# A change to a kernel

A Trainium2 kernel in raw Bass. Each change is traced through the code before it is run; then its result is given, and at the end why.

## The inputs

From the reference program:

~~~python
kernel_name = 'mk_lm_tower_d1_tok_ids1024_r4_df337a'
~~~

The reference program's inputs, by name, type and shape:

~~~text
x: int32 [8, 512]
L0_tok_weight: float32 [8000, 256]
L0_attn_w_aq: float32 [256, 8, 128]
L0_attn_w_ak: float32 [256, 8, 128]
L0_attn_w_av: float32 [256, 8, 128]
L0_attn_w_ao: float32 [8, 128, 256]
L0_ffn_Wr: float32 [256, 8]
L0_ffn_W1: float32 [8, 256, 1024]
L0_ffn_b1: float32 [8, 1024]
L0_ffn_W2: float32 [8, 1024, 256]
L0_ffn_b2: float32 [8, 256]
~~~

## The kernel

This version passes the check below. Parts that the changes do not touch are left out, as marked.

~~~python
import concourse.bass as bass
from concourse import mybir
from concourse.alu_op_type import AluOpType as ALU
from contextlib import ExitStack
F32 = mybir.dt.float32
F32R = mybir.dt.float32r
BF16 = mybir.dt.bfloat16
I32 = mybir.dt.int32
ACT = mybir.ActivationFunctionType
AX = mybir.AxisListType
P = 128
B, T, M = 8, 512, 256
H, D = 8, 128
VOCAB = 8000
N = B * T
TB = T // P
KT = M // P
NB = N // P
E, DI, TOPK = 8, 1024, 1024
EPS = 1e-5
EARLY = 2
ROWS = [(3, 0, 0, 0), (2, 1, 0, 512), (1, 0, 0, 896), (0, 0, 256, 1152)]
P_COL = {ib: col for ib, _, _, col in ROWS}
ROW_AT = {ib: k for k, (ib, _, _, _) in enumerate(ROWS)}
P_COLS = sum((ib + 1) * P for ib in range(TB))
PT_COL = {0: 0, 1: 512, 2: 896, 3: 1152}
# ... lines 27 to 33 stand in the diff
            return ctx.enter_context(nc.sbuf_tensor(name, shape, dt))
        def sem(name):
            return ctx.enter_context(nc.semaphore(name))
        w_qkv = {k: [sb(f"w{k}_{p}", [P, KT, H * D], F32R) for p in ("hi", "lo")] for k in "qkv"}
# ... lines 38 to 52 left out
        xT = [sb(f"xT_{p}", [P, KT, T], F32R) for p in ("hi", "lo")]
# ... lines 54 to 58 left out
        first_low = sb("first_low", [P, P])
# ... lines 60 to 67 left out
        bank = [ctx.enter_context(nc.psum_tensor(f"bank{i}", [P, 512], F32)) for i in range(8)]
# ... lines 69 to 81 left out
        def after(eng, name, count):
            if isinstance(count, int) and count <= 0:
                return
            eng.wait_ge(s[name], count)
# ... lines 86 to 99 left out
        def _(sp):
# ... lines 101 to 131 left out
        def _(pool):
# ... lines 133 to 159 left out
            def norm(b, h, ks):
                alone(pool)
                for k in ks:
                    ib, _, _, col = ROWS[k]
# ... lines 164 to 166 left out
            def add(b, h, x):
# ... lines 168 to 211 left out
        def _(act):
            def hi_of(out, in_, name):
                nc.scalar.activation(out, in_, ACT.Copy).then_inc(s[name], 1)
# ... lines 215 to 255 left out
            def early_logits(g):
                after(act, "early_logits", g + 1)
                nc.scalar.activation(early_lT[g], early_ps[g][0:E, :], ACT.Copy)\
                    .then_inc(s["early_done"], 1)
# ... lines 260 to 269 left out
            def normalise2(b):
# ... lines 271 to 273 left out
                for tb in range(TB):
                    scaled(x2[:, b * TB + tb, :], h2[:, tb, :], rstd2, shift2, tb)\
                        .then_inc(s["x2_ready"], 1)
# ... lines 277 to 287 left out
            def body(b, slots, ok):
                for h in slots:
                    n = b * H + h
                    live = ok(h) and h < H
                    if live:
                        swap(b, h)
                    if h == 5 and not (isinstance(b, int) and b == 0):
# ... lines 295 to 300 stand in the diff
                        early_copy(1)
                    if ok(h - 3):
                        after(act, "o_done", n - 3 + 1)
                        after(act, "out_done", n - 3)
                        hi_of(oT[0][:], o_ps[:], "o_hi")
# ... lines 306 to 331 left out
        def _(dve):
            def low_of(out, in_, hi, name):
                nc.vector.tensor_tensor(out, in_, hi.bitcast(F32), ALU.subtract)\
                    .then_inc(s[name], 1)
# ... lines 336 to 394 left out
            def first_row_low(b, h):
                _, bk, pc, _ = ROWS[3]
# ... lines 397 to 432 left out
            def side_work(b, h, more, half):
                blocks = range(2 * half, 2 * half + 2)
# ... lines 435 to 454 left out
            def body(b, slots, ok):
                for h in slots:
# ... lines 457 to 504 left out
                        early_copy(0)
                    if ok(h - 2):
                        t_low(b, h - 2, 1)
                        t_low(b, h - 2, 2)
# ... lines 509 to 514 stand in the diff
        def _(pe):
            PARTS = [(0, 0), (0, 1), (1, 0)]
            def products(out, pairs, start=True, stop=True):
                todo = [(l[i], r[j]) for l, r in pairs for i, j in PARTS]
                for c, (l, r) in enumerate(todo):
# ... lines 520 to 544 left out
            def values(b, h, i):
# ... lines 546 to 548 left out
                products(proj_ps[i][:], [([t[:, kt, jb * P:(jb + 1) * P] for t in xT],
                                          [w[:, kt, g * 512:(g + 1) * 512] for w in w_qkv["v"]])
                                         for kt in range(KT)]).then_inc(s["v_proj"], 1)
            def scores(b, h, ks):
                n = b * H + h
                for k in ks:
                    ib, bk, pc, _ = ROWS[k]
# ... lines 556 to 567 left out
            def turn(b, h, f):
                n = b * H + h
                after(pe, "o_lo" if f == 1 else "t_lo", n if f == 1 else 3 * n + f // 2)
                for c, (jb, ib) in enumerate(T_FILLS[f][0]):
                    col = P_COL[ib] + jb * P
                    last = nc.tensor.transpose(t_ps[f][:, c * P:(c + 1) * P],
                                               prob[:, h % 2, col:col + P], ident[:])
                last.then_inc(s["t_done"], 1)
# ... lines 576 to 630 left out
            def body(b, slots, ok):
                for h in slots:
# ... lines 633 to 675 left out
                    if ok(h - 2):
                        turn(b, h - 2, 2)
            batches(pe, body)
LIST_A = 32
CH = TOPK // P
# ... lines 681 to 687 stand in the diff
            return ctx.enter_context(nc.sbuf_tensor(name, shape, dt))
        def ps(name, shape=(P, 512)):
            return ctx.enter_context(nc.psum_tensor(name, list(shape), F32))
        NG = NB // TB
        EB = NB // 16
        top, total_e = sb("r_top", [P, NB]), sb("r_total", [P, NB])
        logit = sb("r_logit", [P, NB, E])
        stats, mean_var = sb("r_stats", [P, TB, 6]), sb("r_mean_var", [P, TB, 2])
        rstd, neg_half = sb("r_rstd", [P, TB]), sb("r_neg_half", [P, TB])
# ... lines 697 to 709 left out
        DELTAS = [4.0 ** (b // 2 - 1 - r) for b in BITS for r in range(b // 2)]
        ITERATIONS = len(DELTAS)
# ... lines 712 to 745 left out
        raw1, raw2 = sb("raw1", [P, KT, DI]), sb("raw2", [P, DT, M])
        w1 = [[sb(f"w1_{i}{p}", [P, KT, DI], F32R) for p in ("hi", "lo")] for i in range(2)]
        w2 = [[sb(f"w2_{i}{p}", [P, DT, M], F32R) for p in ("hi", "lo")] for i in range(2)]
        b1_rows = sb("b1_rows", [E * DT, P])
        b1 = sb("b1", [P, E * DT])
        b1_e = [sb(f"b1_e{i}", [P, DT]) for i in range(2)]
        b2 = from_x2(E * M).rearrange("p (e m) -> p e m", m=M)
        got = [from_x2(CH * ROW).rearrange("p (c m) -> p c m", m=ROW) for i in range(2)]
        gate = [sb(f"gate{i}", [P, CH]) for i in range(2)]
        xT = [[sb(f"e_xT{i}{p}", [P, KT, TOPK], F32R) for p in ("hi", "lo")] for i in range(2)]
        hid = sb("hid", [P, 2, HALF])
        hT = [sb(f"hT_{p}", [P, 4, HALF], F32R) for p in ("hi", "lo")]
        y = [sb(f"y{i}", [P, TB, M]) for i in range(2)]
# ... lines 759 to 773 stand in the diff
            if isinstance(count, int) and count <= 0:
                return
            eng.wait_ge(s[name], count)
        def alone(eng):
            eng.sem_inc(s["e_apart"], 1)
# ... lines 779 to 782 left out
        def experts(eng, body):
            for e in range(E):
                body(e, e % 2, e + 1 < E, e + 2 < E)
        wide_iota = iota32[:].unsqueeze(1).to_broadcast([P, NB, LIST_A])
        def spread(x, e):
# ... lines 788 to 793 stand in the diff
            return hT[part][:, t % RING, :]
        @block.sync
        def _(sp):
            def load(e):
                after(sp, "w_lo2", 2 * e)
# ... lines 799 to 802 left out
            sp.dma_start(groups_f[:], a["groups"][:, :, :]).then_inc(s["c_in"], 16)
            sp.dma_start(b1_rows[:], a["b1"].rearrange("e (t p) -> (e t) p", p=P))\
                .then_inc(s["c_in"], 16)
            load(0)
# ... lines 807 to 813 stand in the diff
            sp.wait_ge(s["x2_out"], 16 * B)
            sp.dma_start(b2, a["b2"].rearrange("(o e) m -> o e m", o=1).to_broadcast([P, E, M]))\
                .then_inc(s["b2_in"], 16)
            experts(sp, lambda e, i, more, more2: load(e + 1) if more else None)
            for half in range(2):
                sp.wait_ge(s[f"added{half}"], 16 * TB * E)
        @block.gpsimd
        def _(pool):
            nc.gpsimd.memset(neg_half[:], -0.5).then_inc(s["r_const"], 1)
            nc.gpsimd.iota(expert_i[:], [[1, E], [0, P // E]], base=0, channel_multiplier=0)\
                .then_inc(s["c_const"], 1)
            nc.gpsimd.iota(tok_i[:], [[1, 1]], base=0, channel_multiplier=1)\
                .then_inc(s["c_const"], 1)
            pool.wait_ge(s["r_const"], 1)
            pool.wait_ge(s["r_aggr"], 1)
            nc.gpsimd.tensor_scalar(rstd[:], mean_var[:, :, 1], EPS, None, ALU.add)\
                .then_inc(s["r_eps"], 1)
            pool.wait_ge(s["r_eps"], 1)
            nc.gpsimd.tensor_tensor(rstd[:], rstd[:], neg_half[:], ALU.pow)\
                .then_inc(s["r_rstd"], 1)
            nc.gpsimd.iota(iota_i[:], [[1, LIST_A]], base=0, channel_multiplier=0)\
# ... lines 835 to 840 stand in the diff
                for k in range(3):
                    first = (k + 1) * 4.0 ** (bits // 2 - 1)
                    nc.gpsimd.memset(c[:, k:k + 1], first if k < 2 else 1.0 - 2.0 * first)\
                        .then_inc(s["c_const"], 1)
            for r, delta in enumerate(DELTAS):
                nc.gpsimd.memset(move[:, r, 0:2], delta).then_inc(s["c_const"], 1)
                nc.gpsimd.memset(move[:, r, 2:3], -2.0 * delta).then_inc(s["c_const"], 1)
                last = r + 1 in (SWITCH, ITERATIONS)
                change = delta if last else delta - DELTAS[r + 1]
# ... lines 850 to 855 stand in the diff
                after(pool, "gate_ready", e - 1)
                alone(pool)
# ... lines 858 to 864 stand in the diff
                after(pool, "y_b2", 2 * u + 2)
                alone(pool)
                for c in range(TB):
                    nc.gpsimd.tensor_scalar(y[half][:, c, :], y[half][:, c, :],
                                            gate[i][:, TB * half + c:TB * half + c + 1], 1.0,
                                            ALU.mult, ALU.mult).then_inc(s["y_gated"], 1)
# ... lines 871 to 873 left out
                for c in range(TB):
                    after(pool, "y_gated", TB * u + c + 1)
                    alone(pool)
                    pool.indirect_dma_start(a["out"][:, :],
# ... lines 878 to 880 left out
                        .then_inc(s[f"added{half}"], 16)
            pool.wait_ge(s["score_out"], 16)
            pool.wait_ge(s["h2_out"], 16 * B)
            pool.wait_ge(s["x2_out"], 16 * B)
# ... lines 885 to 893 left out
            for c in range(TB):
                pool.wait_ge(s["last_gated"], c + 1)
                alone(pool)
                pool.indirect_dma_start(a["out"][:, :],
# ... lines 898 to 900 left out
                    .then_inc(s["added1"], 16)
        @block.vector
        def _(dve):
            step = [0]
            def chained(ins):
# ... lines 906 to 926 stand in the diff
            for tb in range(TB):
# ... lines 928 to 941 stand in the diff
                    nc.vector.tensor_scalar(own_i[:], tok_i[:], 4, None, ALU.logical_shift_right)
                    nc.vector.tensor_copy(tok_no[:], tok_i[:])
                    chained(nc.vector.tensor_copy(expert_f[:],
                                                  expert_i[:].rearrange("p e j -> p (e j)")))
                    chained(nc.vector.tensor_copy(own_f[:], own_i[:]))
                    chained(nc.vector.tensor_scalar(expert_f[:], expert_f[:], own_f[:, 0:1], None,
                                                    ALU.is_equal))
                    nc.vector.tensor_copy(groups[:, 0, :], expert_f[:])
# ... lines 950 to 977 stand in the diff
            def search_step(ins):
                at[0] += 1
                ins.then_inc(s["s_step"], 1)
            search_step(nc.vector.tensor_scalar(bits_hi[:], bits, 16, None, ALU.logical_shift_right))
            dve.wait_ge(s["s_step"], at[0])
            search_step(nc.vector.tensor_copy(key[:], bits_hi[:]))
            ready = [at[0]]
            def counts(r):
                c = cand_low if r == SWITCH else cand
                dve.wait_ge(s["s_step"], at[0])
# ... lines 988 to 992 left out
                last.then_inc(s["counted"], 1)
                if r == 0:
                    nc.vector.tensor_scalar(bits_lo[:], bits, 0xffff, None, ALU.bitwise_and)\
                        .then_inc(s["low_bits"], 1)
                search_step(nc.vector.tensor_tensor(base3[:], c[:], back[:, r, :], ALU.add))
                dve.wait_ge(s["totalled"], r + 1)
                search_step(nc.vector.tensor_scalar(enough[:], l_ps[:, 0:3], float(TOPK), None,
                                                    ALU.is_ge, ALU.add, accum_out=steps[:]))
                dve.wait_ge(s["s_step"], at[0])
            for r in range(ITERATIONS):
                counts(r)
                if r + 1 in (SWITCH, ITERATIONS):
                    found = chosen_hi if r + 1 == SWITCH else least
                    search_step(nc.vector.tensor_tensor(found[:], steps[:], base3[:, 0:1], ALU.add))
                    dve.wait_ge(s["s_step"], at[0])
                    if r + 1 == SWITCH:
                        dve.wait_ge(s["key_parts"], 2)
                        search_step(nc.vector.tensor_scalar(chosen_hi[:], chosen_hi[:], 65536.0, None,
                                                            ALU.mult))
                        dve.wait_ge(s["s_step"], at[0])
# ... lines 1013 to 1060 left out
            def one_hots(e):
# ... lines 1062 to 1064 left out
                nc.vector.tensor_tensor(hot_b[:, :, 0, :], spread(at_b, e), wide_iota, ALU.is_equal)\
                    .then_inc(s["l_chain"], 1)
                if e == 0:
                    nc.vector.tensor_tensor(hot_a[:], spread(at_a, e), wide_iota, ALU.is_equal)
                dve.wait_ge(s["l_chain"], e * 3 + (chain0 + 1))
# ... lines 1070 to 1072 left out
                nc.vector.tensor_tensor(hot_b[:, :, 2, :], hot_b[:, :, 0, :],
                                        blk_no[:].unsqueeze(2).to_broadcast([P, NB, LIST_A]),
                                        ALU.mult).then_inc(s["hot_ready"], 1)
            def write_list(e, i):
                after(dve, "listed", e + 1)
                nc.vector.tensor_copy(list_tok[:], l_ps[0:LIST_A, 0:LIST_A]).then_inc(s["l_chain"], 1)
                dve.wait_ge(s["l_chain"], e * 3 + (chain0 + 2))
                nc.vector.scalar_tensor_tensor(list_f[:], l_ps[0:LIST_A, LIST_A:2 * LIST_A], float(P),
                                               list_tok[:], ALU.mult, ALU.add)\
                    .then_inc(s["l_chain"], 1)
                dve.wait_ge(s["l_chain"], e * 3 + (chain0 + 3))
# ... lines 1084 to 1087 left out
                last.then_inc(s["tok_ready"], 1)
# ... lines 1089 to 1091 left out
            def split_weights(e, i, which):
                raw, w = ((raw1, w1), (raw2, w2))[which]
                after(dve, "w_hi2", 2 * (e - 1) + which + 1)
                low(w[i][1][:], raw[:], w[i][0][:], "w_lo2")
            def first_bias(e, i):
                after(dve, "b1_ready", e + 1)
                after(dve, "h_hi", STEPS * (e - 1))
                nc.vector.tensor_scalar(b1_e[i][:], b1[:, bass.ds(e * DT, DT)], 1.0, None, ALU.mult)\
# ... lines 1100 to 1106 stand in the diff
                                        1.0, None, ALU.mult).then_inc(s["gate_ready"], 1)
            def xt_low(e, i, f):
                g, kt = divmod(f, 2)
                after(dve, "e_xt_hi", 4 * e + f + 1)
                cols = slice(g * HALF, (g + 1) * HALF)
                src = first_x_ps[kt] if e == 0 and g == 0 else x_ps
                low(xT[i][1][:, kt, cols], src[:], xT[i][0][:, kt, cols], "e_xt_lo")
            def results(e, half):
                u = 2 * e + half
                after(dve, "down_done", DT * (u + 1))
                dve.wait_ge(s["b2_in"], 16)
                after(dve, f"added{half}", 16 * TB * e)
                for k in range(2):
                    nc.vector.tensor_tensor(
# ... lines 1121 to 1123 left out
                        .then_inc(s["y_b2"], 1)
# ... lines 1125 to 1128 left out
            dve.wait_ge(s["placed"], 2)
# ... lines 1130 to 1133 left out
            def body(e, i, more, more2):
                for t in range(STEPS):
                    k = e * STEPS + t
                    if more and t >= 12:
# ... lines 1138 to 1146 stand in the diff
                    if t == LAG and not (isinstance(e, int) and e == 0):
                        results(e - 1, 1)
                    if t == DT + LAG:
                        results(e, 0)
# ... lines 1151 to 1162 left out
            for c in range(TB):
                dve.wait_ge(s["last_down"], c + 1)
                nc.vector.tensor_tensor(y[1][:, c, :], last_ps[c][:, 0:M], b2[:, E - 1, :], ALU.add)\
                    .then_inc(s["last_b2"], 1)
                dve.wait_ge(s["last_b2"], c + 1)
                nc.vector.tensor_scalar(y[1][:, c, :], y[1][:, c, :], gate[1][:, TB + c:TB + c + 1], None,
                                        ALU.mult).then_inc(s["last_gated"], 1)
        @block.scalar
        def _(act):
            def hi_of(out, in_, name):
                nc.scalar.activation(out, in_, ACT.Copy).then_inc(s[name], 1)
            def split_weights(e, i, which):
                raw, w = ((raw1, w1), (raw2, w2))[which]
# ... lines 1176 to 1178 left out
            def xt_high(e, i, f):
                g, kt = divmod(f, 2)
                after(act, "e_xt_tr", 4 * e + f + 1)
                after(act, "up_done", STEPS * (e - 1))
                src = first_x_ps[kt] if e == 0 and g == 0 else x_ps
                hi_of(xT[i][0][:, kt, g * HALF:(g + 1) * HALF], src[:], "e_xt_hi")
            def first_high(which, half):
                raw, w = ((raw1, w1), (raw2, w2))[which]
                n = (KT, DT)[which] // 2
                rows = slice(half * n, (half + 1) * n)
                act.wait_ge(s["raw_in"], 32)
# ... lines 1190 to 1200 stand in the diff
                    if u >= EARLY + 2:
                        act.wait_ge(s["r_logits_done"], u - 1)
                    nc.scalar.activation(r_lT[u % 2], r_lT_ps[u % 2], ACT.Copy)\
# ... lines 1204 to 1211 stand in the diff
            for r in range(ITERATIONS):
                c = cand_low if r == SWITCH else cand
                act.wait_ge(s["s_step"], SEARCH_AT[r])
                with nc.allow_low_precision(reason="sums of 256 signs are exact in bfloat16"):
                    nc.scalar.activation(signs[:], key[:], ACT.Sign, bias=c[:, 2:3], scale=2.0,
                                         accum_out=count_act[:, 0:1]).then_inc(s["act_counted"], 1)
                if r == 0:
                    nc.scalar.activation(key_hi[:], bits_hi[:], ACT.Copy, scale=65536.0)\
                        .then_inc(s["key_parts"], 1)
                if r == 1:
                    act.wait_ge(s["low_bits"], 1)
                    nc.scalar.activation(key_lo[:], bits_lo[:], ACT.Copy).then_inc(s["key_parts"], 1)
            nc.scalar.activation(gelu_first[:], neg_half[:, 0:1], ACT.Gelu)
            act.wait_ge(s["l_chain"], 1)
            nc.scalar.activation(hot_b[:, :, 1, :], hot_b[:, :, 0, :], ACT.Copy, scale=tok_no[:, 0:1])\
                .then_inc(s["hot_b0"], 1)
            for f in range(2):
                xt_high(0, 0, f)
            def body(e, i, more, more2):
                after(act, "b1_ready", e + 2)
                for t in range(STEPS):
# ... lines 1233 to 1240 stand in the diff
                    nc.scalar.activation(hid[:, t % 2, :], up_ps[t % 2][:], ACT.Gelu, bias=bias)
                    if e < E - 1 or t < DT + RING:
                        after(act, "down_done", k - (RING - 1))
                    nc.scalar.activation(hT_at(0, e, t), up_ps[t % 2][:], ACT.Gelu,
# ... lines 1245 to 1250 left out
        def _(pe):
            PARTS = [(0, 0), (0, 1), (1, 0)]
            def turn_score():
                for c in range(2):
                    last = nc.tensor.transpose(x_ps[:, c * P:(c + 1) * P],
# ... lines 1256 to 1271 stand in the diff
                                                       ident[:])
                        last.then_inc(s["r_tr"], 1)
                if EARLY < g <= NG:
# ... lines 1275 to 1303 stand in the diff
                for n in range(2):
                    nc.tensor.matmul(l_ps[:, 2:3], groups[:, 2, :], count_act[:, n:n + 1],
# ... lines 1306 to 1317 stand in the diff
            last.then_inc(s["turned"], 1)
            def write_list(e):
                after(pe, "hot_ready", e + 1)
                after(pe, "tok_ready", e)
                for t in range(NB):
                    last = nc.tensor.matmul(l_ps[0:LIST_A, 0:2 * LIST_A], hot_a[:, t, :],
                                            hot_b[:, t, 1:3, :].rearrange("p k b -> p (k b)"),
                                            start=t == 0, stop=t == NB - 1)
# ... lines 1326 to 1340 stand in the diff
                after(pe, "h_hi", k - 1)
                todo = [(w1[i][x][:, kt, dt * P:(dt + 1) * P],
                         xT[i][z][:, kt, half * HALF:(half + 1) * HALF])
                        for kt in range(KT) for x, z in PARTS]
                for c, (l, r) in enumerate(todo):
                    if t == 0 and c == len(PARTS):
                        after(pe, "e_xt_lo", 4 * e + 2)
                    last = nc.tensor.matmul(up_ps[t % 2][:], l, r, start=c == 0,
                                            stop=c == len(todo) - 1)
                last.then_inc(s["up_done"], 1)
            def down(e, i, t):
                k = e * STEPS + t
                half, dt = divmod(t, DT)
# ... lines 1354 to 1356 left out
                for c in range(TB):
                    for n, (x, z) in enumerate(PARTS):
                        last = nc.tensor.matmul(
                            y_ps[half][c // 2][:, (c % 2) * M:(c % 2 + 1) * M],
                            hT[x][:, t % RING, c * P:(c + 1) * P], w2[i][z][:, dt, :],
# ... lines 1362 to 1380 stand in the diff
                        down(e, i, t - LAG)
                    elif not (isinstance(e, int) and e == 0):
                        down(e - 1, 1 - i, STEPS + t - LAG)
                    if more2 and t == (4 if e == 0 else 2):
# ... lines 1385 to 1392 stand in the diff
            for c in range(TB):
                for dt in range(DT):
                    t = DT + dt
                    if c == 0:
# ... lines 1397 to 1402 left out
                last.then_inc(s["last_down"], 1)
def build(nc, a):
    ctx = ExitStack()
    with ctx:
        def sb(name, shape):
            return ctx.enter_context(nc.sbuf_tensor(name, shape, F32))
        score_pair = sb("score_pair", [P, 2 * E * NB])
        score = score_pair[:, 0:E * NB].rearrange("p (e b) -> p e b", e=E)
# ... lines 1411 to 1423 stand in the diff
    import concourse.bacc as bacc
    from concourse.bass_utils import run_bass_kernel_spmd
    half = D // 2
    freqs = np.power(np.float32(10000.0), -np.arange(half, dtype=np.float32) / np.float32(half))
# ... lines 1428 to 1431 left out
    later = i[None, :] > i[:, None]
# ... lines 1433 to 1448 left out
    a["rows"] = nc.dram_tensor("routed_rows", (N, ROW), F32, kind="Internal").ap()
# ... lines 1450 to 1452 left out
~~~

## The check

Each version is built for the chip and then run in the instruction-level simulator with its race detector on. The run must end, and the outputs must be finite and agree with the reference within bounds. A version can fail by a data race, a semaphore race, a deadlock, NaN or inf, wrong values, a read of memory that it has not written, or a refusal by the build. The simulator fills memory that was never written with NaN and refuses most reads of bytes that still belong to an earlier tile.

## Change 1, to the kernel above

~~~diff
--- before.py
+++ after.py
@@ -27,7 +27,7 @@
 T_FILLS = [([(2, 2), (2, 3), (3, 3)], 896), ([(0, 0), (0, 1), (0, 2), (0, 3)], 0),
            ([(1, 1), (1, 2), (1, 3)], 512)]
 V_SLOT = {0: [0, 1], 1: [2], 2: [3], 3: [4], 4: [5], 5: [6], 6: [7], 7: []}
-def build_attention(nc, a, ident, h2, x2, wr, early_lT, shared):
+def build_attention(nc, a, ident, h2, x2, wr, wr_pair, early_lT, shared):
     ctx = ExitStack()
     with ctx:
         def sb(name, shape, dt=F32):
@@ -295,6 +295,9 @@
                         normalise2(b - 1)
                     if len(slots) == H and h == 7:
                         normalise(b + 1)
+                    if h == 10:
+                        act.wait_ge(s["wr_in"], 16)
+                        hi_of(wr_pair[:, :, 0:E], wr[:], "wr_hi")
                     if ok(h - 1):
                         exp(b, h - 1, 0)
                     if h == 9:
@@ -509,6 +512,8 @@
                     if h == 3 and not (isinstance(b, int) and b == 0):
                         aggregate2(b - 1)
                     if h == 10:
+                        after(dve, "wr_hi", 1)
+                        low_of(wr_pair[:, :, E:2 * E], wr[:], wr_pair[:, :, 0:E], "wr_lo")
                         evacuate(b)
             batches(dve, body)
         @block.tensor
@@ -681,7 +686,7 @@
 HALF = 512
 DT = DI // P
 ROW = M + E
-def build_middle(nc, a, ident, h2, x2, wr, early_lT, score, score_rows, shared):
+def build_middle(nc, a, ident, h2, x2, wr_pair, early_lT, score, score_rows, shared):
     ctx = ExitStack()
     with ctx:
         def sb(name, shape, dt=F32):
@@ -759,15 +764,16 @@
         up_ps = [ps("up0"), ps("up1")]
         y_ps = [[ps("y00"), ps("y01")], [ps("y10"), ps("y11")]]
         x_ps, l_ps = ps("x_ps"), ps("l_ps")
-        r_xT = [y[i][:].rearrange("p (k t) m -> p k (t m)", k=KT) for i in range(2)]
-        r_lT = [hid[0:E, i, :] for i in range(2)]
+        r_xT = [[xT[1][part][:, :, i * HALF:(i + 1) * HALF] for part in range(2)] for i in range(2)]
+        r_lT = [hid[0:2 * E, i, :] for i in range(2)]
         r_x_ps = y_ps
-        r_lT_ps = [up_ps[i][0:E, :] for i in range(2)]
-        r_l_ps = l_ps[:, 0:NB * E].rearrange("p (b e) -> p b e", e=E)
-        names = """r_tr r_copy0 r_copy1 r_logitsT r_lT r_logits_done r_step r_exp r_score r_const r_aggr r_eps
-            r_rstd c_in b2_in c_const c_step c_groups s_step counted act_counted key_parts low_bits totalled marked ranked turned b1_tr b1_ready placed hot_b0
+        r_lT_ps = [up_ps[i][0:2 * E, :] for i in range(2)]
+        r_l_ps = [bank[:, 0:2 * TB * E].rearrange("p (b k e) -> p b k e", k=2, e=E) for bank in (l_ps, x_ps)]
+        EARLY_G = 5
+        names = """r_tr r_hi r_low r_logitsT r_lT r_logits_done r_step r_exp r_score r_const r_aggr r_eps
+            r_rstd c_in b2_in c_const c_step c_groups r_joined s_step counted act_counted key_parts low_bits totalled marked ranked turned b1_tr b1_ready placed hot_b0
             w_hi0 raw_in w_hi2 w_lo2 up_done down_done h_hi h_lo e_xt_tr e_xt_hi e_xt_lo hot_ready listed
-            tok_ready rows_in00 rows_in01 rows_in10 rows_in11 gate_ready y_b2 y_gated last_down last_b2 last_gated added0 added1 l_chain e_apart""".split()
+            tok_ready first_in0 first_in1 first_in2 first_in3 rows_in00 rows_in01 rows_in10 rows_in11 gate_ready y_b2 y_gated last_down last_b2 last_gated added0 added1 l_chain e_apart""".split()
         s = {n: ctx.enter_context(nc.semaphore(n)) for n in names} | shared
         block = ctx.enter_context(nc.Block())
         def after(eng, name, count):
@@ -788,6 +794,12 @@
             return x[:, bass.ds(e, 1), :].rearrange("p o b -> p (o b)").unsqueeze(2)\
                 .to_broadcast([P, NB, LIST_A])
         first_x_ps = [x_ps, up_ps[1]]
+        def rows_in(eng, e, half):
+            if e == 0 and half == 0:
+                for c in range(TB):
+                    eng.wait_ge(s[f"first_in{c}"], 16)
+                return
+            eng.wait_ge(s[f"rows_in{half}{e % 2}"], 16 * TB * (e // 2 + (1 if e % 2 or half else 0)))
         def hT_at(part, e, t):
             if e == E - 1 and t >= DT + RING:
                 return xT[0][part][:].rearrange("p k (h n) -> p (k h) n", n=HALF)[:, t - DT - RING, :]
@@ -807,7 +819,7 @@
             sp.wait_ge(s["x2_ready"], NB)
             sp.dma_start(a["rows"].rearrange("(b p) m -> p b m", p=P)[:, NB - TB:NB, 0:M],
                          x2[:, NB - TB:NB, :]).then_inc(s["x2_out"], 16)
-            sp.wait_ge(s["r_score"], 2)
+            sp.wait_ge(s["r_score"], 4)
             sp.dma_start(a["rows"].rearrange("(b p) m -> p b m", p=P)[:, :, M:ROW],
                          score_rows[:]).then_inc(s["score_out"], 16)
             sp.wait_ge(s["r_tr"], 2 * (NG - EARLY))
@@ -835,6 +847,7 @@
                 .then_inc(s["c_const"], 1)
             nc.gpsimd.iota(blk_i[:], [[1, NB]], base=0, channel_multiplier=0)\
                 .then_inc(s["c_const"], 1)
+            pool.wait_ge(s["x2_ready"], NB)
             nc.gpsimd.memset(all_ones[:], 1.0).then_inc(s["c_const"], 1)
             nc.gpsimd.memset(count_act[:, 1:2], 2.0 * P).then_inc(s["c_const"], 1)
             for c, bits in ((cand, BITS[0]), (cand_low, BITS[1])):
@@ -850,6 +863,18 @@
                 for k in range(3):
                     nc.gpsimd.memset(back[:, r, k:k + 1], change * (6.0 if k == 2 else -(k + 1.0)))\
                         .then_inc(s["c_const"], 1)
+            def first_low(which, half):
+                raw, w = ((raw1, w1), (raw2, w2))[which]
+                n = (KT, DT)[which] // 2
+                rows = slice(half * n, (half + 1) * n)
+                pool.wait_ge(s["w_hi0"], 2 * which + half + 1)
+                last = nc.gpsimd.tensor_tensor(w[0][1][:, rows, :], raw[:, rows, :],
+                                               w[0][0][:, rows, :].bitcast(F32), ALU.subtract)
+                if half:
+                    last.then_inc(s["w_lo2"], 1)
+            for which in range(2):
+                for half in range(2):
+                    first_low(which, half)
             def gather(e, i):
                 after(pool, "tok_ready", e + 1)
                 after(pool, "e_xt_tr", 4 * (e - 1))
@@ -858,7 +883,7 @@
                 for c in range(CH):
                     pool.indirect_dma_start(got[i][:, c, :], None, a["rows"][:, :],
                                             bass.IndirectOffsetOnAxis(tokens[e][:, c:c + 1], 0))\
-                        .then_inc(s[f"rows_in{c // TB}{i}"], 16)
+                        .then_inc(s[f"first_in{c}" if e == 0 and c < TB else f"rows_in{c // TB}{i}"], 16)
             def add(e, i, half):
                 u = 2 * e + half
                 after(pool, "gate_ready", e + 1)
@@ -906,21 +931,39 @@
                 step[0] += 1
                 ins.then_inc(s["c_step"], 1)
                 dve.wait_ge(s["c_step"], step[0])
-            def copy_half(g):
-                dve.wait_ge(s["r_tr"], 2 * (g - EARLY) + 2)
-                if g >= EARLY + 2:
-                    dve.wait_ge(s["r_logitsT"], g - EARLY - 1)
-                nc.vector.tensor_copy(r_xT[g % 2][:, 1, :], r_x_ps[g % 2][1][:])\
-                    .then_inc(s["r_copy1"], 1)
-            def first_low(which, half):
-                raw, w = ((raw1, w1), (raw2, w2))[which]
-                n = (KT, DT)[which] // 2
-                rows = slice(half * n, (half + 1) * n)
-                dve.wait_ge(s["w_hi0"], 2 * which + half + 1)
-                last = nc.vector.tensor_tensor(w[0][1][:, rows, :], raw[:, rows, :],
-                                               w[0][0][:, rows, :].bitcast(F32), ALU.subtract)
-                if half:
-                    last.then_inc(s["w_lo2"], 1)
+            def router_low(g):
+                for kt in range(KT):
+                    dve.wait_ge(s["r_hi"], KT * g + kt + 1)
+                    nc.vector.tensor_tensor(r_xT[g % 2][1][:, kt, :], r_x_ps[g % 2][kt][:],
+                                            r_xT[g % 2][0][:, kt, :].bitcast(F32), ALU.subtract)\
+                        .then_inc(s["r_low"], 1)
+            def join(g):
+                dve.wait_ge(s["r_logits_done"], g + 1)
+                blocks = slice(TB * g, TB * (g + 1))
+                nc.vector.tensor_copy(logit[:, blocks, :], r_l_ps[g % 2][:, :, 0, :])\
+                    .then_inc(s["r_joined"], 2 if g < EARLY else 1)
+                if g < EARLY:
+                    return
+                dve.wait_ge(s["r_joined"], 2 * g + 1)
+                nc.vector.tensor_tensor(logit[:, blocks, :], logit[:, blocks, :], r_l_ps[g % 2][:, :, 1, :],
+                                        ALU.add).then_inc(s["r_joined"], 1)
+            def below_top(blocks):
+                n = blocks.stop - blocks.start
+                dve.wait_ge(s["r_joined"], 2 * blocks.stop // TB)
+                chained(nc.vector.tensor_reduce(top[:, blocks], logit[:, blocks, :], AX.X, ALU.max))
+                nc.vector.tensor_tensor(logit[:, blocks, :], logit[:, blocks, :],
+                                        top[:, blocks].unsqueeze(2).to_broadcast([P, n, E]),
+                                        ALU.subtract).then_inc(s["r_exp"], 1)
+            def scores_of(blocks):
+                n = blocks.stop - blocks.start
+                chained(nc.vector.tensor_reduce(total_e[:, blocks], logit[:, blocks, :], AX.X, ALU.add))
+                chained(nc.vector.reciprocal(total_e[:, blocks], total_e[:, blocks]))
+                share = total_e[:, blocks].unsqueeze(2).to_broadcast([P, n, E])
+                nc.vector.tensor_tensor(score[:, :, blocks].rearrange("p e b -> p b e"),
+                                        logit[:, blocks, :], share, ALU.mult).then_inc(s["r_score"], 1)
+                nc.vector.tensor_tensor(score_rows[:, blocks, :], logit[:, blocks, :], share, ALU.mult)\
+                    .then_inc(s["r_score"], 1)
+            sooner, later = slice(0, TB * EARLY_G), slice(TB * EARLY_G, NB)
             for tb in range(TB):
                 last = nc.vector.bn_stats(stats[:, tb, :], h2[:, tb, :])
             chained(last)
@@ -928,14 +971,17 @@
                 last = nc.vector.bn_aggr(mean_var[:, tb, :], stats[:, tb, :])
             last.then_inc(s["r_aggr"], 1)
             for g in (EARLY, EARLY + 1):
-                copy_half(g)
+                router_low(g)
+                join(g - EARLY)
             dve.wait_ge(s["r_rstd"], 1)
             for tb in range(TB):
                 nc.vector.tensor_scalar(x2[:, NB - TB + tb, :], h2[:, tb, :], mean_var[:, tb, 0:1],
                                         rstd[:, tb:tb + 1], ALU.subtract, ALU.mult)\
                     .then_inc(s["x2_ready"], 1)
             for g in range(EARLY + 2, NG):
-                copy_half(g)
+                router_low(g)
+                if g >= EARLY + 3:
+                    join(g - 3)
                 if g == 4:
                     dve.wait_ge(s["c_in"], 32)
                     dve.wait_ge(s["c_const"], 2)
@@ -950,28 +996,23 @@
                     nc.vector.tensor_scalar(groups[:, 2, :], expert_f[:], 0.5, None, ALU.mult)
                     nc.vector.tensor_tensor(groups[:, 1, :], expert_f[:], groups_f[:, 1, :], ALU.mult)\
                         .then_inc(s["c_groups"], 1)
-                if g == 4:
-                    dve.wait_ge(s["b1_tr"], 1)
-                    nc.vector.tensor_copy(b1[:], x_ps[:, 0:E * DT]).then_inc(s["b1_ready"], 1)
                 if g == 5:
-                    dve.wait_ge(s["c_const"], 12 + 5 * ITERATIONS)
+                    dve.wait_ge(s["c_const"], 4)
                     nc.vector.tensor_copy(iota32[:], iota_i[:])
                     chained(nc.vector.tensor_copy(blk_no[:], blk_i[:]))
-                if g >= 4:
-                    first_low((g - 4) // 2, g % 2)
-            dve.wait_ge(s["r_logits_done"], NG)
-            chained(nc.vector.tensor_reduce(top[:], r_l_ps, AX.X, ALU.max))
-            nc.vector.tensor_tensor(logit[:], r_l_ps, top[:].unsqueeze(2).to_broadcast([P, NB, E]),
-                                    ALU.subtract).then_inc(s["r_exp"], 1)
-            dve.wait_ge(s["r_exp"], 2)
-            chained(nc.vector.tensor_reduce(total_e[:], logit[:], AX.X, ALU.add))
-            chained(nc.vector.reciprocal(total_e[:], total_e[:]))
-            nc.vector.tensor_tensor(score[:].rearrange("p e b -> p b e"), logit[:],
-                                    total_e[:].unsqueeze(2).to_broadcast([P, NB, E]), ALU.mult)\
-                .then_inc(s["r_score"], 1)
-            nc.vector.tensor_tensor(score_rows[:], logit[:],
-                                    total_e[:].unsqueeze(2).to_broadcast([P, NB, E]), ALU.mult)\
-                .then_inc(s["r_score"], 1)
+                if g == NG - 1:
+                    below_top(sooner)
+                    join(g - 2)
+                    dve.wait_ge(s["r_exp"], 2)
+                    scores_of(sooner)
+                    join(g - 1)
+                    join(g)
+                    below_top(later)
+            dve.wait_ge(s["r_exp"], 4)
+            scores_of(later)
+            dve.wait_ge(s["b1_tr"], 1)
+            nc.vector.tensor_copy(b1[:], up_ps[0][:, 0:E * DT]).then_inc(s["b1_ready"], 1)
+            dve.wait_ge(s["c_const"], 12 + 5 * ITERATIONS)
             dve.wait_ge(s["turned"], 1)
             bits = x_ps[:, 0:2 * P].bitcast(I32)
             at = [0]
@@ -1100,7 +1141,7 @@
                     .then_inc(s["b1_ready"], 1)
             def gates(e, i):
                 for half in range(2):
-                    after(dve, f"rows_in{half}{i}", 16 * TB * (e // 2 + 1))
+                    rows_in(dve, e, half)
                 after(dve, "y_gated", CH * (e - 1))
                 nc.vector.tensor_scalar(gate[i][:],
                                         got[i][:, :, bass.ds(e + M, 1)].rearrange("p c o -> p (c o)"),
@@ -1138,9 +1179,9 @@
                         xt_low(e + 1, 1 - i, t - 12)
                     if more and t == 15:
                         gates(e + 1, 1 - i)
-                    if isinstance(e, int) and e == 0 and t in (3, 4):
-                        xt_low(0, 0, t - 1)
-                    if isinstance(e, int) and e == 0 and t == 4:
+                    if e == 0 and t in (6, 7):
+                        xt_low(0, 0, t - 4)
+                    if e == 0 and t == 7:
                         gates(0, 0)
                     after(dve, "h_hi", k + 1)
                     low(hT_at(1, e, t), hid[:, t % 2, :], hT_at(0, e, t), "h_lo")
@@ -1190,11 +1231,15 @@
                 hi_of(w[0][0][:, rows, :], raw[:, rows, :], "w_hi0")
             for g in range(EARLY, NG + 1):
                 if g < NG:
-                    act.wait_ge(s["r_tr"], 2 * (g - EARLY) + 1)
                     if g >= EARLY + 2:
                         act.wait_ge(s["r_logitsT"], g - EARLY - 1)
-                    nc.scalar.activation(r_xT[g % 2][:, 0, :], r_x_ps[g % 2][0][:], ACT.Copy)\
-                        .then_inc(s["r_copy0"], 1)
+                    for kt in range(KT):
+                        act.wait_ge(s["r_tr"], KT * (g - EARLY) + kt + 1)
+                        hi_of(r_xT[g % 2][0][:, kt, :], r_x_ps[g % 2][kt][:], "r_hi")
+                if g == NG:
+                    act.wait_ge(s["r_exp"], 1)
+                    nc.scalar.activation(logit[:, 0:TB * EARLY_G, :], logit[:, 0:TB * EARLY_G, :], ACT.Exp)\
+                        .then_inc(s["r_exp"], 1)
                 if g > EARLY:
                     u = g - 1
                     act.wait_ge(s["r_logitsT"], u - EARLY + 1)
@@ -1204,8 +1249,9 @@
                         .then_inc(s["r_lT"], 1)
                 if 3 <= g < 7:
                     first_high((g - 3) // 2, (g - 3) % 2)
-            act.wait_ge(s["r_exp"], 1)
-            nc.scalar.activation(logit[:], logit[:], ACT.Exp).then_inc(s["r_exp"], 1)
+            act.wait_ge(s["r_exp"], 3)
+            nc.scalar.activation(logit[:, TB * EARLY_G:NB, :], logit[:, TB * EARLY_G:NB, :], ACT.Exp)\
+                .then_inc(s["r_exp"], 1)
             act.wait_ge(s["r_const"], 1)
             act.wait_ge(s["c_const"], 12 + 5 * ITERATIONS)
             nc.scalar.activation(sign_first[:], neg_half[:, 0:1], ACT.Sign)
@@ -1233,8 +1279,8 @@
                     k = e * STEPS + t
                     if more and t >= 12:
                         xt_high(e + 1, 1 - i, t - 12)
-                    if isinstance(e, int) and e == 0 and t in (3, 4):
-                        xt_high(0, 0, t - 1)
+                    if e == 0 and t in (6, 7):
+                        xt_high(0, 0, t - 4)
                     bias = b1_e[i][:, t % DT:t % DT + 1]
                     after(act, "up_done", k + 1)
                     after(act, "h_lo", k - 1)
@@ -1256,16 +1302,19 @@
                                                score[:].rearrange("p e (b c) -> p c (e b)", c=2)[:, c, :],
                                                ident[:])
                 last.then_inc(s["turned"], 1)
+            def warm(n):
+                for _ in range(n):
+                    nc.tensor.matmul(y_ps[0][1][:], w1[0][0][:, 0, 0:P], w1[0][0][:, 0, 0:HALF],
+                                     start=True, stop=True)
             def total(which, n):
                 return nc.tensor.matmul(l_ps[:, 0:n], groups[:, which, :], count_bf[:, 0:n],
                                         start=True, stop=True)
-            pe.wait_ge(s["wr_in"], 16)
             for g in range(EARLY, NG + 2):
                 if g < NG:
                     pe.wait_ge(s["x2_ready"], TB * (g + 1))
                     for kt in range(KT):
                         if g >= EARLY + 2:
-                            pe.wait_ge(s[f"r_copy{kt}"], g - EARLY - 1)
+                            pe.wait_ge(s["r_low"], KT * (g - EARLY - 2) + kt + 1)
                         for tb in range(TB):
                             last = nc.tensor.transpose(r_x_ps[g % 2][kt][:, tb * P:(tb + 1) * P],
                                                        x2[:, TB * g + tb, kt * P:(kt + 1) * P],
@@ -1275,29 +1324,43 @@
                     u = g - 1
                     if u >= EARLY + 2:
                         pe.wait_ge(s["r_lT"], u - EARLY - 1)
-                    for kt in range(KT):
-                        pe.wait_ge(s[f"r_copy{kt}"], u - EARLY + 1)
-                        last = nc.tensor.matmul(r_lT_ps[u % 2], wr[:, kt, :], r_xT[u % 2][:, kt, :],
-                                                start=kt == 0, stop=kt == KT - 1)
+                    if u == EARLY:
+                        pe.wait_ge(s["wr_lo"], 1)
+                    for part in range(2):
+                        for kt in range(KT):
+                            pe.wait_ge(s[("r_hi", "r_low")[part]], KT * (u - EARLY) + kt + 1)
+                            last = nc.tensor.matmul(r_lT_ps[u % 2], wr_pair[:, kt, :],
+                                                    r_xT[u % 2][part][:, kt, :],
+                                                    start=part + kt == 0, stop=part + kt == KT)
                     last.then_inc(s["r_logitsT"], 1)
+                if g == NG + 1:
+                    pe.wait_ge(s["w_hi0"], 1)
+                    warm(3)
                 if g >= 2:
                     u = g - 2
                     if u < EARLY:
                         pe.wait_ge(s["early_done"], u + 1)
                     else:
                         pe.wait_ge(s["r_lT"], u - EARLY + 1)
+                    if u >= 2:
+                        pe.wait_ge(s["r_joined"], 2 * (u - 1))
                     for tb in range(TB):
-                        src = early_lT[u] if u < EARLY else r_lT[u % 2]
-                        last = nc.tensor.transpose(r_l_ps[:, TB * u + tb, :],
-                                                   src[:, tb * P:(tb + 1) * P], ident[0:E, 0:E])
+                        if u < EARLY:
+                            last = nc.tensor.transpose(r_l_ps[u % 2][:, tb, 0, :],
+                                                       early_lT[u][:, tb * P:(tb + 1) * P],
+                                                       ident[0:E, 0:E])
+                            continue
+                        last = nc.tensor.transpose(
+                            r_l_ps[u % 2][:, tb].rearrange("p k e -> p (k e)"),
+                            r_lT[u % 2][:, tb * P:(tb + 1) * P], ident[0:2 * E, 0:2 * E])
                     last.then_inc(s["r_logits_done"], 1)
-                if g == 3:
-                    pe.wait_ge(s["c_in"], 32)
-                    nc.tensor.transpose(x_ps[:, 0:E * DT], b1_rows[:], ident[0:E * DT, 0:E * DT])\
-                        .then_inc(s["b1_tr"], 1)
-            pe.wait_ge(s["b1_ready"], 1)
-            pe.wait_ge(s["r_score"], 1)
+            pe.wait_ge(s["c_in"], 32)
+            nc.tensor.transpose(up_ps[0][:, 0:E * DT], b1_rows[:], ident[0:E * DT, 0:E * DT])\
+                .then_inc(s["b1_tr"], 1)
+            warm(8)
+            pe.wait_ge(s["r_score"], 3)
             turn_score()
+            warm(5)
             pe.wait_ge(s["c_groups"], 1)
             for r in range(ITERATIONS):
                 pe.wait_ge(s["act_counted"], r + 1)
@@ -1306,12 +1369,14 @@
                                      start=n == 0, stop=n == 1)
                 pe.wait_ge(s["counted"], r + 1)
                 total(0, 2).then_inc(s["totalled"], 1)
+                warm(3)
             pe.wait_ge(s["counted"], ITERATIONS + 1)
             for k, terms in enumerate([((0, 0), (1, 1)), ((1, 0), (1, 1))]):
                 for n, (which, col) in enumerate(terms):
                     last = nc.tensor.matmul(l_ps[:, 4 + k:5 + k], groups[:, which, :],
                                             count_bf[:, col:col + 1], start=n == 0, stop=n == 1)
             last.then_inc(s["ranked"], 1)
+            warm(12)
             pe.wait_ge(s["marked"], 1)
             for c in range(2):
                 last = nc.tensor.transpose(x_ps[:, c * P:(c + 1) * P], rank[:, c, :], ident[:])
@@ -1326,15 +1391,29 @@
                 last.then_inc(s["listed"], 1)
             def turn(e, i, f):
                 g, kt = divmod(f, 2)
-                after(pe, f"rows_in{g}{i}", 16 * TB * (e // 2 + 1))
-                first = e == 0 and g == 0
-                if not first:
-                    after(pe, "e_xt_lo", 4 * e + f)
-                out = first_x_ps[kt] if first else x_ps
+                rows_in(pe, e, g)
+                after(pe, "e_xt_lo", 4 * e + f)
                 for c in range(TB):
-                    last = nc.tensor.transpose(out[:, c * P:(c + 1) * P],
+                    last = nc.tensor.transpose(x_ps[:, c * P:(c + 1) * P],
                                                got[i][:, TB * g + c, kt * P:(kt + 1) * P], ident[:])
                 last.then_inc(s["e_xt_tr"], 1)
+            def first_turn():
+                for c in range(TB):
+                    warm(2)
+                    pe.wait_ge(s[f"first_in{c}"], 16)
+                    for kt in range(KT):
+                        last = nc.tensor.transpose(first_x_ps[kt][:, c * P:(c + 1) * P],
+                                                   got[0][:, c, kt * P:(kt + 1) * P], ident[:])
+                        if c == TB - 1:
+                            last.then_inc(s["e_xt_tr"], 1)
+                warm(2)
+            def first_up():
+                todo = [(kt, 0, x) for kt in range(KT) for x in range(2)] + [(kt, 1, 0) for kt in range(KT)]
+                for c, (kt, z, x) in enumerate(todo):
+                    pe.wait_ge(s[("e_xt_hi", "e_xt_lo")[z]], kt + 1)
+                    last = nc.tensor.matmul(up_ps[0][:], w1[0][x][:, kt, 0:P], xT[0][z][:, kt, 0:HALF],
+                                            start=c == 0, stop=c == len(todo) - 1)
+                last.then_inc(s["up_done"], 1)
             def up(e, i, t):
                 k = e * STEPS + t
                 half, dt = divmod(t, DT)
@@ -1362,19 +1441,24 @@
                             start=dt == 0 and c % 2 == 0 and n == 0,
                             stop=dt == DT - 1 and c % 2 == 1 and n == 2)
                 last.then_inc(s["down_done"], 1)
+            warm(16)
             pe.wait_ge(s["hot_b0"], 1)
             write_list(0)
+            warm(18)
             write_list(1)
-            for f in range(2):
-                turn(0, 0, f)
+            first_turn()
             def body(e, i, more, more2):
                 for t in range(STEPS):
                     if t == 0:
-                        after(pe, "e_xt_lo", 4 * e + 1)
                         after(pe, "w_lo2", 2 * e + 2)
+                        if e > 0:
+                            after(pe, "e_xt_lo", 4 * e + 1)
                     if t == DT:
                         after(pe, "e_xt_lo", 4 * e + 4)
-                    up(e, i, t)
+                    if e == 0 and t == 0:
+                        first_up()
+                    else:
+                        up(e, i, t)
                     if e == E - 1 and t >= DT + LAG:
                         continue
                     if t >= LAG:
@@ -1385,8 +1469,8 @@
                         write_list(e + 2)
                     if more and 11 <= t < 15:
                         turn(e + 1, 1 - i, t - 11)
-                    if isinstance(e, int) and e == 0 and t in (2, 3):
-                        turn(0, 0, t)
+                    if e == 0 and t in (5, 6):
+                        turn(0, 0, t - 3)
             experts(pe, body)
             e = E - 1
             after(pe, "y_b2", e * 4)
@@ -1411,13 +1495,14 @@
         score_rows = score_pair[:, E * NB:2 * E * NB].rearrange("p (b e) -> p b e", e=E)
         ident = sb("ident", [P, P])
         shared = {n: ctx.enter_context(nc.semaphore(n))
-                  for n in "wr_in x2_ready h2_out x2_out score_out early_done".split()}
+                  for n in "wr_in wr_hi wr_lo x2_ready h2_out x2_out score_out early_done".split()}
         with (nc.sbuf_tensor("x2", [P, NB, M], F32) as x2, nc.sbuf_tensor("h2", [P, TB, M], F32) as h2,
               nc.sbuf_tensor("wr", [P, KT, E], F32) as wr,
+              nc.sbuf_tensor("wr_pair", [P, KT, 2 * E], F32R) as wr_pair,
               nc.sbuf_tensor("early_l1", [E, T], F32) as early_l1):
             early_lT = [score_pair[0:E, :], early_l1[:]]
-            build_attention(nc, a, ident, h2, x2, wr, early_lT, shared)
-            build_middle(nc, a, ident, h2, x2, wr, early_lT, score, score_rows, shared)
+            build_attention(nc, a, ident, h2, x2, wr, wr_pair, early_lT, shared)
+            build_middle(nc, a, ident, h2, x2, wr_pair, early_lT, score, score_rows, shared)
 def kernel(x, L0_tok_weight, L0_attn_w_aq, L0_attn_w_ak, L0_attn_w_av, L0_attn_w_ao,
            L0_ffn_Wr, L0_ffn_W1, L0_ffn_b1, L0_ffn_W2, L0_ffn_b2):
     import numpy as np
~~~

### Trace

1. Hunks in order.
- Attention signature: `wr_pair` is added.
- ACT, h == 10: waits `wr_in` 16, writes `wr_pair[:, :, 0:E]`, increments `wr_hi`. DVE, h == 10: waits `wr_hi` 1, writes `wr_pair[:, :, E:2 * E]`, increments `wr_lo`.
- Middle aliases: `r_xT` moves from `y` to halves of `xT[1]` (hi and lo). `r_lT` and `r_lT_ps` grow to 16 rows. `r_l_ps` is split over `l_ps` and `x_ps`. New semaphores: `r_hi r_low r_joined first_in0..3`.
- `rows_in` helper. SP waits `r_score` 4. Pool waits `x2_ready` NB before its memsets. `first_low` moves to Pool. The first gathers use `first_in{c}`.
- DVE: `copy_half` becomes `router_low`; `join`, `below_top` and `scores_of` are added; b1 is copied from `up_ps[0]`; e == 0 slots shift.
- ACT: `hi_of` twice per g, and Exp in two parts.
- PE: `warm`, waits on `r_low`, four router matmuls per group, pair transposes, b1 transpose moved, `first_turn`, `first_up`, turns at t 5 and 6.
- `build`: allocates `wr_pair` and the shared `wr_hi wr_lo`.

2. Space and operands. `wr_pair` is 2*16*4 = 128 bytes per partition, which is small. `xT[1][part]` is [P, 2, 1024] F32R, so the slice `i * HALF:(i + 1) * HALF` gives [P, 2, 512] and `r_xT[g % 2][part][:, kt, :]` gives 512 columns. The matmul has stationary `wr_pair[:, kt, :]` [128, 16] and moving [128, 512], both F32R, into `up_ps[i][0:16, :]`, one 2 KiB bank. Shapes agree.

3. `wr_pair` contents. Are all 16 columns written before the PE reads? ACT writes 0:8, DVE 8:16 after `after(dve, "wr_hi", 1)`. PE does `pe.wait_ge(s["wr_lo"], 1)` at u == EARLY, and `wr_lo` follows `wr_hi`. That covers both halves. The dispatch that reaches h == 10 is left out, in `batches`; `evacuate(b)` sat in the same DVE branch already.

4. Bank use by `join`. Transposes for u go to bank u % 2. For u = 2 PE waits `r_joined` 2*(2-1) = 2, which `join(0)` gives by its increment of 2. For u = 3 the wait is 4, given by `join(1)`. For u = 4 it is 6: `join(2)` makes 5, waits `2 * g + 1` = 5, then makes 6. For u = 7 it is 12, the end of `join(5)`. The counts agree.

5. `below_top(sooner)`: blocks.stop = 20, so the wait is 40 // 4 = 10, the value after `join(4)`, called at g = 7 as `join(g - 3)`. `below_top(later)` waits 64 // 4 = 16, after `join(7)`. These counts also close.

6. Router copy handshake, ACT side. The loop begins at g = EARLY = 2. At g = 2, ACT waits `r_tr` 1, then 2, and raises `r_hi` to 1 and 2. At g = 3 it waits `r_tr` 3 and 4 and raises `r_hi` to 3 and 4. Then, since g > EARLY, it waits `r_logitsT` u - EARLY + 1 = 1. At g = 4 it would raise `r_hi` to 5 and 6, but only after that wait and after its own `r_logitsT` wait of 1.

7. DVE side. `router_low(2)` is called first in `for g in (EARLY, EARLY + 1)`. It executes `dve.wait_ge(s["r_hi"], KT * g + kt + 1)`, which is 2*2 + 0 + 1 = 5. The index is not reduced by EARLY, whereas the PE waits `KT * (u - EARLY) + kt + 1` on the same semaphore. Does some other increment make up the 4? `r_hi` is named in the `names` of `build_middle`, so it is a fresh semaphore, and attention's shared names do not hold it. In the printed lines only `hi_of(r_xT..., "r_hi")` raises it, with increments of 1. The wait of 5 therefore needs ACT's g = 4 trip.

8. PE side. At g = 2 it waits `x2_ready` 12 and makes `r_tr` 2, then transposes `early_lT[0]`. At g = 3 it waits `x2_ready` 16, makes `r_tr` 4, and for u = 2 waits `wr_lo` 1. Part 0 waits `r_hi` 1 and 2, which are met. Part 1 waits `r_low` 2*0 + 0 + 1 = 1. `r_low` is raised only in `router_low`, after the wait of 5. `r_logitsT` becomes 1 only by the matmul after it.

9. The cycle is: DVE waits for `r_hi` 5, which ACT gives only after `r_logitsT` 1; PE gives `r_logitsT` 1 only after `r_low` 1; DVE gives `r_low` 1 only after `r_hi` 5. The highest value `r_hi` can have is 4. Each engine's stream is in order, so no timing avoids it.

10. Could something fail before that? Work up to this point in the middle block: `bn_stats`, `bn_aggr`, Pool's memset, iotas and rstd ops, the PE transposes into `y_ps` and PE's two part-0 router matmuls into `up_ps[0]`. ACT writes the hi half of `xT[1]`, which PE's part-0 matmuls read after `r_hi` 1 and 2; the SP loads go to `groups_f`, `b1_rows`, raw1 and raw2. PE g = 2 writes bank 0 (`l_ps`) and g = 3 has not reached `x_ps`. No two accesses there lack an order. In attention, `wr_pair` has the `wr_hi` wait between its two engines, and its `wr` read on DVE comes after `wr_hi`, hence after `wr_in`.

11. Remaining places, briefly. Pool's `x2_ready` NB wait comes after its rstd work, so alone it would not stop anything; DVE's wait of `c_const` 4 at g = 5 needs iotas that stand ahead of it. `first_low` on Pool waits `w_hi0` 1 to 4 in order. `first_up` orders its reads by `e_xt_hi` and `e_xt_lo` kt + 1. Turns 2 and 3 at t = 5 and 6 come before the copies at t = 6 and 7. PE's b1 transpose into `up_ps[0]` follows `r_lT` 6, so ACT has read group 6 out of that bank. None of these is reached.

12. Weighing: the only certain fault found is the unshifted index in `router_low`, which blocks DVE, ACT and PE on every schedule at the first router group. The forecast is a run that never ends, stopped as a deadlock.

Verdict before the run: it deadlocks (chance of passing: 3 in 100).

### Result

The version deadlocked.

~~~text
DeadlockException: Deadlock detected!
simulate(): machine quiescent with 33 timeline(s) still parked — deadlock:
  core 0 I-11388: parked on SemWait { wait: SyncWait { sync_type: semaphore, id: 103, ant_name: Some("x2_ready"), wait_mode: sem_ge_imm, wait_value: Some(32), wait_reg: None }, receive_overhead_ns: 0 }
  core 0 I-11430: parked on SemWait { wait: SyncWait { sync_type: semaphore, id: 103, ant_name: Some("x2_ready"), wait_mode: sem_ge_imm, wait_value: Some(32), wait_reg: None }, receive_overhead_ns: 35 }
  core 0 I-12195: parked on SemWait { wait: SyncWait { sync_type: semaphore, id: 169, ant_name: Some("r_hi"), wait_mode: sem_ge_imm, wait_value: Some(5), wait_reg: None }, receive_overhead_ns: 7 }
[cut]
~~~

## Trying a fix

Step 7 found this fault: the printed `r_hi` wait of 5 is the first wait in `router_low(2)`, whose index lacks the EARLY shift. The two `x2_ready` waits of 32 fit SP and Pool, held behind DVE's last x2 writes. The message is cut. Only the DVE line needs mending.

~~~diff
--- before.py
+++ after.py
@@ -934,5 +934,5 @@
             def router_low(g):
                 for kt in range(KT):
-                    dve.wait_ge(s["r_hi"], KT * g + kt + 1)
+                    dve.wait_ge(s["r_hi"], KT * (g - EARLY) + kt + 1)
                     nc.vector.tensor_tensor(r_xT[g % 2][1][:, kt, :], r_x_ps[g % 2][kt][:],
                                             r_xT[g % 2][0][:, kt, :].bitcast(F32), ALU.subtract)\
~~~

For g = 2 the waits become 1 and 2, and for g = 7 they become 11 and 12, matching ACT's twelve increments. `router_low` can then release PE and the rest of the chain. The recounted `r_joined`, `r_exp`, `r_logits_done` and `first_in` waits close. The remaining risk is a second fault in code never reached so far, such as an alias set in a left-out line under the moved Pool work or `warm`. Passing is likely. Chance of passing: 85 in 100.

The patched version passed the check.

The run confirms that the shifted index ends the deadlock and that the recounted waits close; the patched version was not run on a chip. The patch cures the fault: the four earliest `r_hi` waits now ask for 1 to 4. It gives up no overlap and no part of change 1, and adds no order. No other printed place needs mending, and the feared second fault did not appear.

## Why change 1 failed

The rule comes from the code: a wait must ask for a count that can be reached by increments which are not themselves held behind that wait. Here that means counting from the base at which the increments start. Before the change, the replaced `copy_half` kept to it by subtracting the base in its own wait, `2 * (g - EARLY) + 2`.

A chip would likely hang too (not run): the wait's value is unreachable in any timing, and the Trainium skill's debugging page ("Debugging Trainium Hangs") lists unsatisfiable semaphore waits as a cause of hangs.

The trace in hindsight. The forecast was right, by the real cause. Step 7 decided it, by comparing the index with PE's `KT * (u - EARLY) + kt + 1`; steps 6, 8 and 9 closed the cycle. These four steps hold.

One sentence is false, though it does not touch the cause: step 11 ends with "None of these is reached", but Pool does reach its `pool.wait_ge(s["x2_ready"], NB)`. The rstd work ahead of it needs only `r_const`, `r_aggr` and Pool's own `r_eps`, and DVE raises `r_aggr` before `router_low`. Pool therefore parks there as a result of the cycle.

Step 3 rested on the unprinted dispatch to h == 10. The patched version's pass supports that assumption, and it also agrees with the checks of steps 4, 5 and 11. The trace named no second fault, and the run showed none.

To carry over. When a loop that starts at an offset gets a new semaphore, compute the first wait on every engine and compare it with the highest count the producer can reach before it blocks. One consumer that subtracts the offset and another that does not is a sign that one of them needs a recount.
